# Rescheduling the router's selection, the next expert's weight splits and the Gelu table load around the start of the expert phase

A Trainium2 kernel in raw Bass, reviewed for correctness before it was run.

## The reference

~~~python
import numpy as np
import jax
import jax.numpy as jnp
def _softmax(x, axis=-1):
    return jax.nn.softmax(x, axis=axis)
def _gelu(x):
    return jax.nn.gelu(x, approximate=True)
def _silu(x):
    return jax.nn.silu(x)
def _sigmoid(x):
    return jax.nn.sigmoid(x)
def _layernorm(x, axis=-1, eps=1e-05):
    m = jnp.mean(x, axis=axis, keepdims=True)
    v = jnp.var(x, axis=axis, keepdims=True)
    return (x - m) / jnp.sqrt(v + eps)
def _scatter_add(tgt, idx, src, axis=0):
    return tgt.at[idx].add(src)
def _segment_sum(src, seg, n):
    return jax.ops.segment_sum(src, seg, n)
kernel_name = 'mk_flamingo_gated_d1_seqx_r4_1cbab5'
def setup_inputs(seed: int=0):
    np.random.seed(seed)
    _w = jnp.asarray
    def _rec_inputs():
        import jax
        import jax.numpy as jnp
        _rk = jax.random.key(seed)
        x = -0.0002928 + 1 * jax.random.normal(jax.random.fold_in(_rk, 1), (2, 1024, 256), jnp.float32)
        _lenS = 1024 - jax.random.randint(jax.random.fold_in(_rk, 7), (2,), 0, max(1, 1024 // 4) + 1, jnp.int32)
        _lenS2 = 64 - jax.random.randint(jax.random.fold_in(_rk, 8), (2,), 0, max(1, 64 // 4) + 1, jnp.int32)
        _ctx_1024P = jax.random.normal(jax.random.fold_in(_rk, 11), (2, 16, 256), jnp.float32)
        _ctx_1024c = jax.random.dirichlet(jax.random.fold_in(_rk, 511), 0.3 * jnp.ones((16,), jnp.float32), (2, 64))
        _ctx_1024t = jnp.einsum('bsk,bkd->bsd', _ctx_1024c, _ctx_1024P)
        _ctx_1024t = _ctx_1024t * jax.lax.rsqrt(jnp.mean(jnp.square(_ctx_1024t)) + 1e-12) * 0.953939
        ctx_1024 = -1.39393e-06 + 0.999914 * (_ctx_1024t + 0.3 * jax.random.normal(jax.random.fold_in(_rk, 611), (2, 64, 256), jnp.float32))
        _g = jax.random.normal(jax.random.fold_in(_rk, 9001), (2, 1), jnp.float32)
        _g = jnp.sign(_g) * jnp.maximum(jnp.abs(_g), 1.0) + (_g == 0) * 1.0
        g_xattn = _g[0]
        g_ffn = _g[1]
        return (x, ctx_1024, g_xattn, g_ffn)
    x, ctx_1024, g_xattn, g_ffn = _rec_inputs()
    def _L0_xattn_setup():
        import jax, jax.numpy as jnp
        import numpy as np
        B, N, D_MODEL, H, DH = (2, 512, 256, 16, 64)
        SCALE = DH ** (-0.5)
        key = jax.random.key(seed)
        ks = jax.random.split(key, 6)
        def lin(k, fan_in, shape):
            return jax.random.normal(k, shape, dtype=jnp.float32) / np.sqrt(fan_in)
        return {'x': jax.random.normal(ks[0], (B, N, D_MODEL), dtype=jnp.float32), 'context': jax.random.normal(ks[1], (B, N, D_MODEL), dtype=jnp.float32), 'Wq': lin(ks[2], D_MODEL, (D_MODEL, H * DH)), 'Wk': lin(ks[3], D_MODEL, (D_MODEL, H * DH)), 'Wv': lin(ks[4], D_MODEL, (D_MODEL, H * DH)), 'Wo': lin(ks[5], H * DH, (H * DH, D_MODEL)), 'bo': jnp.zeros((D_MODEL,), dtype=jnp.float32)}
    _L0_xattn_all = _L0_xattn_setup()
    _L0_xattn_in = {k: v for k, v in _L0_xattn_all.items() if k in ('Wq', 'Wk', 'Wv', 'Wo', 'bo')}
    del _L0_xattn_all
    def _L0_ffn_setup():
        import jax, jax.numpy as jnp
        import numpy as np
        B, T, H = (8, 512, 256)
        F = 1024
        E = 8
        TOP_K = 2
        key = jax.random.key(seed)
        ks = jax.random.split(key, 6)
        s_h = 1.0 / np.sqrt(H)
        s_f = 1.0 / np.sqrt(F)
        return {'hidden_states': jax.random.normal(ks[0], (B, T, H), dtype=jnp.float32), 'gate_w': jax.random.uniform(ks[1], (H, E), minval=-s_h, maxval=s_h, dtype=jnp.float32), 'w1': jax.random.uniform(ks[2], (E, H, F), minval=-s_h, maxval=s_h, dtype=jnp.float32), 'b1': jax.random.uniform(ks[3], (E, F), minval=-s_h, maxval=s_h, dtype=jnp.float32), 'w2': jax.random.uniform(ks[4], (E, F, H), minval=-s_f, maxval=s_f, dtype=jnp.float32), 'b2': jax.random.uniform(ks[5], (E, H), minval=-s_f, maxval=s_f, dtype=jnp.float32)}
    _L0_ffn_all = _L0_ffn_setup()
    _L0_ffn_in = {k: v for k, v in _L0_ffn_all.items() if k in ('gate_w', 'w1', 'b1', 'w2', 'b2')}
    del _L0_ffn_all
    return {'x': x, 'ctx_1024': ctx_1024, 'g_xattn': g_xattn, 'g_ffn': g_ffn, 'L0_xattn_Wq': _L0_xattn_in['Wq'], 'L0_xattn_Wk': _L0_xattn_in['Wk'], 'L0_xattn_Wv': _L0_xattn_in['Wv'], 'L0_xattn_Wo': _L0_xattn_in['Wo'], 'L0_xattn_bo': _L0_xattn_in['bo'], 'L0_ffn_gate_w': _L0_ffn_in['gate_w'], 'L0_ffn_w1': _L0_ffn_in['w1'], 'L0_ffn_b1': _L0_ffn_in['b1'], 'L0_ffn_w2': _L0_ffn_in['w2'], 'L0_ffn_b2': _L0_ffn_in['b2']}
def reference(x, ctx_1024, g_xattn, g_ffn, L0_xattn_Wq, L0_xattn_Wk, L0_xattn_Wv, L0_xattn_Wo, L0_xattn_bo, L0_ffn_gate_w, L0_ffn_w1, L0_ffn_b1, L0_ffn_w2, L0_ffn_b2):
    import jax
    import jax.numpy as jnp
    def _L0_xattn_ref(x, context, Wq, Wk, Wv, Wo, bo):
        import jax, jax.numpy as jnp
        import numpy as np
        B, N, D_MODEL, H, DH = (2, 512, 256, 16, 64)
        SCALE = DH ** (-0.5)
        b, n, _ = x.shape
        m = context.shape[1]
        q = (x @ Wq).reshape(b, n, H, DH)
        k = (context @ Wk * SCALE).reshape(b, m, H, DH)
        v = (context @ Wv).reshape(b, m, H, DH)
        scores = jnp.einsum('bihd,bjhd->bhij', q, k)
        attn = jax.nn.softmax(scores, axis=-1)
        out = jnp.einsum('bhij,bjhd->bihd', attn, v)
        out = out.reshape(b, n, H * DH)
        return out @ Wo + bo
    def _L0_ffn_ref(hidden_states, gate_w, w1, b1, w2, b2):
        import jax, jax.numpy as jnp
        import numpy as np
        B, T, H = (8, 512, 256)
        F = 1024
        E = 8
        TOP_K = 2
        b, t, h = hidden_states.shape
        seq_rep = hidden_states.mean(axis=1)
        router_logits = seq_rep @ gate_w
        probs = jax.nn.softmax(router_logits.astype(jnp.float32), axis=-1)
        top_w, top_i = jax.lax.top_k(probs, TOP_K)
        top_w = top_w / top_w.sum(axis=-1, keepdims=True)
        top_w = top_w.astype(hidden_states.dtype)
        combine = jnp.zeros((b, E), dtype=hidden_states.dtype)
        combine = combine.at[jnp.arange(b)[:, None], top_i].set(top_w)
        out = jnp.zeros_like(hidden_states)
        for e in range(E):
            hmid = jax.nn.gelu(jnp.einsum('bth,hf->btf', hidden_states, w1[e]) + b1[e], approximate=False)
            y = jnp.einsum('btf,fh->bth', hmid, w2[e]) + b2[e]
            out = out + combine[:, e][:, None, None] * y
        return out
    x = x + jnp.tanh(g_xattn[0]) * _L0_xattn_ref(_layernorm(x, axis=-1), ctx_1024, L0_xattn_Wq, L0_xattn_Wk, L0_xattn_Wv, L0_xattn_Wo, L0_xattn_bo)
    x = x + jnp.tanh(g_ffn[0]) * _L0_ffn_ref(_layernorm(x, axis=-1), L0_ffn_gate_w, L0_ffn_w1, L0_ffn_b1, L0_ffn_w2, L0_ffn_b2)
    return x
_drawn_inputs = setup_inputs
def setup_inputs(seed=0):
    import zlib
    import numpy as np
    out = dict(_drawn_inputs(seed))
    spreads = {'L0_xattn_bo': (0.0, 0.1)}
    factors = {'L0_ffn_b1': 7.112, 'L0_ffn_b2': 5.272}
    for name, (base, spread) in spreads.items():
        noise = np.random.default_rng([zlib.crc32(name.encode()), seed]).standard_normal(out[name].shape)
        drawn = base * np.exp(spread * noise) if base else spread * noise
        out[name] = jnp.asarray(drawn.astype(out[name].dtype))
    for name, factor in factors.items():
        out[name] = (out[name] * factor).astype(out[name].dtype)
    return out
~~~

## The kernel before

This version passed the check below.

Parts that the change does not touch are left out, as marked.

~~~python
import concourse.bass as bass
from concourse import mybir
from contextlib import ExitStack
def gated_cross_attention_moe_kernel(nc, x, ctx_tokens, g_xattn, g_ffn, Wq, Wk, Wv, Wo, bo,
                                     gate_w, w1, b1, w2, b2, out):
    f32 = mybir.dt.float32
    f32r = mybir.dt.float32r
    u32 = mybir.dt.uint32
    i32 = mybir.dt.int32
    ALU = mybir.AluOpType
    ACT = mybir.ActivationFunctionType
    AX = mybir.AxisListType.X
    ds = bass.ds
    P = 128
    B, S, D = x.shape
    M = ctx_tokens.shape[1]
    HD = Wq.shape[1]
    DH = 64
    H = HD // DH
    E, _, F = w1.shape
    TOP = 2
    NT = B * S // P
    TB = S // P
    KD = D // P
    NP = HD // P
    NF = F // P
    HM = H * M
    CH = 512
    NCH = S // CH
    BANK = 512
    NQ = B * TOP
    SCALE = DH ** -0.5
    EPS = 1e-5
    LEAD, LAG = 2, 3
# ... lines 35 to 67 left out
    row = place("row", [1, 16, E])
    idx = place("idx", [1, B, E], u32)
    hot = place("hot", [1, TOP + 1, E])
    hotT = place("hotT", [E, TOP + 1])
    ones_row = place("ones_row", [1, P])
    iota_row = place("iota_row", [1, E])
    b1sel = place("b1sel", [P, B, NF, TOP])
    b2sel = place("b2sel", [P, B, KD])
    swt = place("swt", [P, NQ])
    bo_row = place("bo_row", [1, D])
    bo_parts = place("bo_parts", [1, 2 * D], f32r)
    one_r = place("one_r", [1, P], f32r)
    first = [cursor[0]]
    wq_sb = place("wq_sb", [P, KD, HD], at=first)
    wk_sb = place("wk_sb", [P, KD, HD], at=first)
    wv_sb = place("wv_sb", [P, KD, HD], at=first)
    wo_sb = place("wo_sb", [P, NP, D], at=first)
    wqT = place("wqT", [P, NP, D], at=first)
    kbd = place("kbd", [P, NP, B, P], at=first)
    vbd = place("vbd", [P, NP, B, P], at=first)
    ctx_sb = place("ctx_sb", [P, D], at=first)
    ctxT = place("ctxT", [P, KD, P], at=first)
    first2 = [cursor[0]]
    stage_w1 = [place("stage_w1_0", [P, KD, F], at=first2)]
    stage_w2 = [place("stage_w2_0", [P, NF, D], at=first2)]
    w1_hi = [place("w1_hi_0", [P, KD, F], f32r, at=first2)]
    w1_lo = [place("w1_lo_0", [P, KD, F], f32r, at=first2)]
    w2_hi = [place("w2_hi_0", [P, NF, D], f32r, at=first2)]
    w2_lo = [place("w2_lo_0", [P, NF, D], f32r, at=first2)]
    first3 = [first2[0]]
    oT = place("oT", [P, KD, S], at=first2)
# ... lines 99 to 123 left out
    assert second2[0] <= third[0] and third[0] <= second[0]
    def as_f32(ap):
        return ap.bitcast(f32)
    stack = ExitStack()
    with stack:
        ps = stack.enter_context(nc.psum_tensor("ps", [P, 8, BANK], f32))
        def sem(name):
            return stack.enter_context(nc.semaphore(name))
# ... lines 132 to 151 left out
                             "hotT_done", "hotT_ready", "sel_done", "sel_ready"))
        staged_w1 = [sem("staged_w1_0"), sem("staged_w1_1")]
        staged_w2 = [sem("staged_w2_0"), sem("staged_w2_1")]
        w_hi_done, w_lo_done = sem("w_hi_done"), sem("w_lo_done")
        h_done, gelu_done, hhi_ready, hlo_ready, w2_done = (
            sem(n) for n in ("h_done", "gelu_done", "hhi_ready", "hlo_ready", "w2_done"))
        FREE_BANKS, FREE_GELS, FREE_SPLITS = 2, 2, 4
        PIECES0 = 4
        Y1_FROM = 5
        MEANS_AT, LOGITS_AT, PROBS_AT, SELECT_AT = 9, 10, 11, 12
        def y1_tiles(n):
            return range(TB + 2 * (n - Y1_FROM), TB + 2 * (n - Y1_FROM) + 2) if Y1_FROM <= n < Y1_FROM + TB // 2 else ()
        def over_chunks(eng, q, body):
            if q == 0:
                for c in range(NCH):
                    body(c)
            else:
                with eng.Fori(0, NCH) as c:
                    body(c)
        oT_ready, oTT_done, x2_done, stored = (
            sem(n) for n in ("oT_ready", "oTT_done", "x2_done", "stored"))
        groups = ([("ctxT", 0)] + [("kT", i) for i in range(2)] + [("wqT", i) for i in range(4)]
                  + [("A", i) for i in range(8)] + [("vT", i) for i in range(2)]
                  + [("VW", i) for i in range(8)])
        number = {g: n for n, g in enumerate(groups)}
        EARLY = number[("vT", 0)]
        GRP_BANK = {g: n % 8 if n < EARLY else 4 + (n - EARLY) % 3 for n, g in enumerate(groups)}
        GRP_BEFORE = {g: next((h for h in reversed(groups[:n]) if GRP_BANK[h] == GRP_BANK[g]), None)
# ... lines 180 to 182 left out
        for kind, i in groups:
            who = "act" if kind in ("kT", "wqT", "vT") and i % 2 == 0 else "dve"
            counts[who] += 1
            reader[(kind, i)] = (who, counts[who])
        def wait_group_read(eng, kind, i):
            who, n = reader[(kind, i)]
            eng.wait_ge(grp_act if who == "act" else grp_dve, n)
        LOGITS = [0, 6]
        STEPS = list(range(-LEAD, NT + LAG))
        Y_FROM = TB + LAG + 1
        ROUTE_AT = Y_FROM + TB // 2
        LOOP0, LOOP1 = LAG + 1, Y_FROM
        assert (LOOP1 - LOOP0) % 2 == 0 and ROUTE_AT == NT
        def run_steps(eng, step, value_groups=lambda: None, norm_begins=lambda: None, route=lambda: None,
                      before_last=lambda s: None):
            for s in STEPS:
# ... lines 199 to 223 left out
        def _(sp):
# ... lines 225 to 237 left out
            for q in range(NQ):
                b, slot = q // TOP, q % TOP
                if q < TOP:
                    sp.wait_ge(*((x1_done, 1) if slot == 0 else (out_done, NT)))
                else:
                    sp.wait_ge(w_lo_done, PIECES0 + 2 * NCH * NF * (q - TOP))
                sp.wait_ge(idx_ready, b + 1)
                e = sp.value_load(idx[0:1, b, slot:slot + 1], min_val=0, max_val=E - 1)
                sp.dma_start(stage_w1[slot][:, :, :],
                             w1[ds(e, 1), :, :].rearrange("o (k p) n -> p (o k) n", p=P)).then_inc(staged_w1[slot], 16)
                sp.dma_start(stage_w2[slot][:, :, :],
                             w2[ds(e, 1), :, :].rearrange("o (k p) n -> p (o k) n", p=P)).then_inc(staged_w2[slot], 16)
            with sp.Fori(0, NT // 2) as i:
                sp.wait_ge(x2_done, i + 1)
                sp.dma_start(out[ds(i * 2 * P, 2 * P), :].rearrange("(t p) d -> p t d", p=P),
                             xt[:, ds(i * 2, 2), :]).then_inc(stored, 16)
            sp.wait_ge(stored, 16 * (NT // 2))
        @block.gpsimd
        def _(pool):
# ... lines 257 to 263 left out
            for e in range(E):
                last = nc.gpsimd.memset(iota_row[:, e:e + 1], float(e))
            last.then_inc(rows_ready, 1)
            def step(s, par):
                t = s - 1
                if active(t):
# ... lines 270 to 272 left out
                    nc.gpsimd.tensor_tensor(pr, pr, rs[:, q, :].unsqueeze(2).broadcast_to([P, H, M]),
                                            ALU.mult).then_inc(mul_done, 1)
                t = s + LEAD
                if active(t):
# ... lines 277 to 281 left out
                    nc.gpsimd.tensor_tensor(xn[:, par, :], xn[:, par, :], rstd1[:, ds(t, 1)].broadcast_to([P, D]),
                                            ALU.mult).then_inc(xn_ready, 1)
            pool.wait_ge(ln_ready, 1)
            run_steps(pool, step)
            pool.wait_ge(ln_ready, 3)
            for t in range(TB, NT):
# ... lines 288 to 291 left out
                nc.gpsimd.tensor_tensor(yb[:, t % 2, :], yb[:, t % 2, :], rstd2[:, t:t + 1].broadcast_to([P, D]),
                                        ALU.mult).then_inc(y_ready, 1)
        @block.scalar
        def _(act):
            act.dma_start(gg[:, 0:1], g_xattn.rearrange("(o n) -> o n", o=1).broadcast_to([P, 1])).then_inc(ld_small, 16)
            act.dma_start(gg[:, 1:2], g_ffn.rearrange("(o n) -> o n", o=1).broadcast_to([P, 1])).then_inc(ld_small, 16)
            act.dma_start(bo_row[:, :], bo.rearrange("(o n) -> o n", o=1)).then_inc(ld_small, 16)
            act.dma_start(gate_sb[:, :, :], gate_w.rearrange("(k p) e -> p k e", p=P)).then_inc(ld_small, 16)
            def y_high(t, bank, c0, until):
                act.wait_ge(yT_done, until)
                for k in range(KD):
                    last = nc.scalar.activation(yT_hi[:, k, t * P:(t + 1) * P],
                                                ps[:, bank, c0 + k * P:c0 + (k + 1) * P],
                                                ACT.Copy, accum_out=ysum[:, k, t:t + 1])
                last.then_inc(yhi_ready, 1)
            def route(b):
                act.wait_ge(route_sub, b + 1)
                nc.scalar.activation(row[:, 2, :], row[:, 1, :], ACT.Exp).then_inc(route_exp, 1)
            def group(kind, i):
                n = number[(kind, i)]
                bank = ps[:, GRP_BANK[(kind, i)], :]
                if kind in ("kT", "vT") and i % 2 == 0:
                    act.wait_ge(grp_done, n + 1)
                    act.wait_ge(zeros_ready, 3)
                    dst = kbd if kind == "kT" else vbd
                    for h in range(2):
                        r = slice(h * DH, (h + 1) * DH)
                        last = nc.scalar.activation(
                            dst[r, 4 * i:4 * i + 4, :, h * M:(h + 1) * M],
                            bank[r, :].rearrange("p (m b j) -> p m b j", m=4, b=B), ACT.Copy,
                            scale=SCALE if kind == "kT" else 1.0)
                    last.then_inc(grp_act, 1)
                if kind == "wqT" and i % 2 == 0:
                    act.wait_ge(grp_done, n + 1)
                    nc.scalar.activation(wqT[:, 2 * i:2 * i + 2, :],
# ... lines 327 to 340 left out
            nc.scalar.activation(tg[:, :], gg[:, :], ACT.Tanh).then_inc(tanh_done, 1)
            def value_groups():
                act.wait_ge(tanh_done, 1)
                for g in groups[EARLY:]:
                    group(*g)
            def step(s, par):
                t = s - 2
                if active(t):
# ... lines 349 to 367 left out
                    nc.scalar.activation(xT_hi[:, q, :, :], ps[:, 7, 0:D].rearrange("p (k i) -> p k i", k=KD),
                                         ACT.Copy).then_inc(xhi_ready, 1)
                t = s
                if active(t):
                    act.wait_ge(max_done, t + 1)
                    wait_pos(act, pT_done, 2 * (t - 1))
                    for h in range(H // 2, H):
                        c0 = h * M
                        last = nc.scalar.activation(sx[:, par, c0:c0 + M], ps[:, 2 * par + 1, c0 - BANK:c0 - BANK + M],
                                                    ACT.Exp, bias=mx[:, par, h:h + 1],
                                                    accum_out=sm[:, par, h:h + 1])
                    last.then_inc(head_done, 1)
            run_steps(act, step, value_groups, route=lambda: route(0))
            act.wait_ge(staged_w1[0], 16)
            for half in range(2):
                cols = slice(half * F // 2, (half + 1) * F // 2)
                nc.scalar.activation(w1_hi[0][:, :, cols], stage_w1[0][:, :, cols], ACT.Copy).then_inc(w_hi_done, 1)
            act.wait_ge(staged_w2[0], 16)
            act.wait_ge(sel_ready, 1)
            for half in range(2):
                rows = slice(half * NF // 2, (half + 1) * NF // 2)
                nc.scalar.activation(w2_hi[0][:, rows, :], stage_w2[0][:, rows, :], ACT.Copy,
                                     scale=swt[:, 0:1]).then_inc(w_hi_done, 1)
            def finish(b, chunks):
                act.wait_ge(w2_done, (b + 1) * TOP * NCH * NF + FREE_SPLITS)
                for c in chunks:
                    if b > 0:
                        act.wait_ge(oTT_done, (b - 1) * (TB // 2) + (c + 1) * (TB // 2 // NCH))
                    for d in range(KD):
                        nc.scalar.activation(oT[:, d, c * CH:(c + 1) * CH], ps[:, 2 * c + d, :], ACT.Identity,
                                             bias=b2sel[:, b, d:d + 1]).then_inc(oT_ready, 1)
            act.sem_inc(gelu_done, FREE_BANKS)
            for q in range(NQ):
                b, slot = q // TOP, q % TOP
                if slot == 0 and b > 0:
                    finish(b - 1, range(NCH))
                if slot == TOP - 1 and b + 1 < B:
                    act.wait_ge(sel_ready, b + 2)
                def chunk(c):
                    for f in range(NF):
                        n = (c + q * NCH) * NF + f
                        act.wait_ge(h_done, n + 1)
                        act.wait_ge(hlo_ready, n + 1)
                        nc.scalar.activation(gel[:, f % 2, :], ps[:, 4 + f % 2, :], ACT.Gelu,
                                             bias=b1sel[:, b, f, slot:slot + 1]).then_inc(gelu_done, 1)
                        if q + 1 < NQ:
                            nxt = 1 - slot
                            if f == 0:
                                act.wait_ge(w2_done, q * NCH * NF + FREE_SPLITS)
                                act.wait_ge(staged_w1[nxt], ((q + 1) // TOP + 1) * 16)
                                act.wait_ge(staged_w2[nxt], ((q + 1) // TOP + 1) * 16)
                            nc.scalar.activation(w1_hi[nxt][:, ds(c, 1), f * P:(f + 1) * P],
                                                 stage_w1[nxt][:, ds(c, 1), f * P:(f + 1) * P],
                                                 ACT.Copy).then_inc(w_hi_done, 1)
                            nc.scalar.activation(w2_hi[nxt][:, f, ds(c * P, P)], stage_w2[nxt][:, f, ds(c * P, P)],
                                                 ACT.Copy, scale=swt[:, q + 1:q + 2]).then_inc(w_hi_done, 1)
                        if q == 0:
                            for t in y1_tiles(n):
                                y_high(t, 6 + t % 2, 0, t + 1)
                            if n == PROBS_AT:
                                route(1)
                over_chunks(act, q, chunk)
            finish(B - 1, range(NCH))
        @block.vector
        def _(dve):
            ln = [0]
            def link(ins):
# ... lines 435 to 457 left out
            def x_stats(b, parts=range(4)):
                if 0 in parts:
                    dve.wait_ge(ld_x[b], 16)
                    with dve.Fori(0, TB // 4) as i:
                        for j in range(4):
                            t = i * 4 + (b * TB + j)
                            nc.vector.bn_stats(stats1[:, ds(t, 1), :].rearrange("p o s -> p (o s)"),
                                               xt[:, ds(t, 1), :].rearrange("p o d -> p (o d)")).then_inc(stats_done, 1)
                    dve.wait_ge(stats_done, (b + 1) * TB)
                norm(b, mean1, rstd1, parts)
                if 3 in parts:
                    dve.sem_inc(ln_ready, 1)
            def group(kind, i):
# ... lines 471 to 492 left out
                if kind == "A":
# ... lines 494 to 497 left out
                    nc.vector.tensor_tensor(view[1], bank.rearrange("p (m b x) -> p m b x", m=2, b=B),
                                            as_f32(view[0]), ALU.subtract).then_inc(grp_dve, 1)
                if kind == "VW":
                    dve.wait_ge(grp_hi, 8 + i + 1)
# ... lines 502 to 505 left out
            for g in groups[:EARLY]:
                group(*g)
            def value_groups():
                dve.wait_ge(tanh_done, 1)
                nc.vector.tensor_scalar(bo_parts[:, 0:D], bo_row[:, :], tg[0:1, 0:1], None, ALU.mult).then_inc(tgbo_ready, 1)
                dve.wait_ge(tgbo_ready, 1)
                nc.vector.scalar_tensor_tensor(bo_parts[:, D:2 * D], bo_row[:, :], tg[0:1, 0:1],
                                               as_f32(bo_parts[:, 0:D]), ALU.mult, ALU.subtract).then_inc(tgbo_ready, 1)
                dve.wait_ge(rows_ready, 1)
                nc.vector.tensor_copy(one_r[:, :], ones_row[:, :]).then_inc(tgbo_ready, 1)
                for g in groups[EARLY:]:
                    group(*g)
            def step(s, par):
                t = s - LAG
                if active(t):
# ... lines 521 to 525 left out
                    dve.wait_ge(x1_done, t + 1)
                    nc.vector.bn_stats(stats2[:, ds(t, 1), :].rearrange("p o s -> p (o s)"), tile).then_inc(stats_done, 1)
                t = s - 2
                if active(t):
# ... lines 530 to 553 left out
                if active(t):
                    q = (par + 1) % 2
                    dve.wait_ge(xhi_ready, t + 1)
                    nc.vector.tensor_tensor(xT_lo[:, q, :, :], ps[:, 7, 0:D].rearrange("p (k i) -> p k i", k=KD),
                                            as_f32(xT_hi[:, q, :, :]), ALU.subtract).then_inc(xlo_ready, 1)
                t = s
                if active(t):
# ... lines 561 to 571 left out
            def y_tile(t, done):
                wait_pos(dve, yT_done, done)
                nc.vector.tensor_scalar(yb[:, t % 2, :], xt[:, t, :], mean2[:, t:t + 1], rstd2[:, t:t + 1],
                                        ALU.subtract, ALU.mult).then_inc(y_ready, 1)
            def y_low(t, bank, c0, until):
                dve.wait_ge(yhi_ready, until)
                nc.vector.tensor_tensor(yT_lo[:, :, t * P:(t + 1) * P],
                                        ps[:, bank, c0:c0 + D].rearrange("p (k i) -> p k i", k=KD),
                                        as_f32(yT_hi[:, :, t * P:(t + 1) * P]), ALU.subtract).then_inc(ylo_ready, 1)
            def norm_begins():
                dve.wait_ge(stats_done, NT + TB)
# ... lines 583 to 585 left out
            def route_means(b):
                link(nc.vector.tensor_reduce(rep[:, :, b:b + 1], ysum[:, :, b * TB:(b + 1) * TB], AX, ALU.add))
                nc.vector.tensor_scalar(rep[:, :, b:b + 1], rep[:, :, b:b + 1], 1.0 / S, None,
                                        ALU.mult).then_inc(rep_ready, 1)
            def route_max(b):
                dve.wait_ge(logits_done, b + 1)
                lg = ps[0:1, LOGITS[b], 0:E]
                link(nc.vector.tensor_reduce(row[:, 10, 0:1], lg, AX, ALU.max))
                nc.vector.tensor_scalar(row[:, 1, :], lg, row[:, 10, 0:1], None, ALU.subtract).then_inc(route_sub, 1)
            def route_probs(b):
                dve.wait_ge(route_exp, b + 1)
                link(nc.vector.tensor_reduce(row[:, 11, 0:1], row[:, 2, :], AX, ALU.add))
# ... lines 598 to 600 left out
                nc.vector.max_index(idx[:, b, :], row[:, 4, :], row[:, 3, :]).then_inc(idx_ready, 1)
            def route_shares(b):
                link(nc.vector.tensor_tensor(row[:, 7, 0:1], row[:, 4, 0:1], row[:, 4, 1:2], ALU.add))
                dve.wait_ge(idx_ready, b + 1)
                nc.vector.tensor_copy(row[:, 6, :], idx[:, b, :])
                link(nc.vector.reciprocal(row[:, 8, 0:1], row[:, 7, 0:1]))
                link(nc.vector.tensor_scalar(row[:, 9, 0:TOP], row[:, 4, 0:TOP], row[:, 8, 0:1], None, ALU.mult))
                link(nc.vector.tensor_scalar(row[:, 13, 0:TOP], row[:, 9, 0:TOP], tg[0:1, 1:2], None, ALU.mult))
                for slot in range(TOP):
                    last = nc.vector.tensor_scalar(hot[:, slot, :], iota_row[:, :], row[:, 6, slot:slot + 1],
                                                   None, ALU.is_equal)
                link(last)
                link(nc.vector.tensor_scalar(hot[:, TOP, :], hot[:, 0, :], row[:, 13, 0:1], None, ALU.mult))
                nc.vector.scalar_tensor_tensor(hot[:, TOP, :], hot[:, 1, :], row[:, 13, 1:2], hot[:, TOP, :],
                                               ALU.mult, ALU.add).then_inc(hot_ready, 1)
            def route_read(b):
                dve.wait_ge(hotT_done, b + 1)
                nc.vector.tensor_copy(hotT[:, :], ps[0:E, LOGITS[b], 16:16 + TOP + 1]).then_inc(hotT_ready, 1)
            def route_picked(b):
                dve.wait_ge(sel_done, b + 1)
                sel = ps[:, LOGITS[b] + 1, :]
                nc.vector.tensor_copy(b1sel[:, b, :, :], sel[:, 0:NF * TOP].rearrange("p (f q) -> p f q", q=TOP))
                nc.vector.tensor_copy(b2sel[:, b, :], sel[:, 32:32 + KD])
                link(nc.vector.tensor_copy(swt[:, b * TOP:(b + 1) * TOP], sel[:, 64:64 + TOP]))
                dve.sem_inc(sel_ready, 1)
            def route_first():
                route_means(0)
                route_max(0)
                route_probs(0)
                route_shares(0)
            def before_last(s):
                if s == ROUTE_AT + 1:
                    route_read(0)
                if s == NT + LAG - 1:
                    route_picked(0)
                    for half in range(2):
                        cols = slice(half * F // 2, (half + 1) * F // 2)
                        dve.wait_ge(w_hi_done, half + 1)
                        nc.vector.tensor_tensor(w1_lo[0][:, :, cols], stage_w1[0][:, :, cols],
                                                as_f32(w1_hi[0][:, :, cols]), ALU.subtract).then_inc(w_lo_done, 1)
            run_steps(dve, step, value_groups, norm_begins, route_first, before_last)
            for half in range(2):
                rows = slice(half * NF // 2, (half + 1) * NF // 2)
                dve.wait_ge(w_hi_done, 2 + half + 1)
                nc.vector.scalar_tensor_tensor(w2_lo[0][:, rows, :], stage_w2[0][:, rows, :], swt[:, 0:1],
                                               as_f32(w2_hi[0][:, rows, :]), ALU.mult,
                                               ALU.subtract).then_inc(w_lo_done, 1)
            def along_expert_0(n):
# ... lines 649 to 652 left out
                if n == 3:
                    dve.sem_inc(ln_ready, 1)
                for t in y1_tiles(n):
                    y_low(t, 6 + t % 2, 0, t + 1)
                if n == MEANS_AT:
                    route_means(1)
                if n == LOGITS_AT:
                    route_max(1)
                if n == PROBS_AT:
                    route_probs(1)
                if n == SELECT_AT:
                    route_shares(1)
            def second_residual(pair):
                tiles = xt[:, 2 * pair:2 * pair + 2, :]
                dve.wait_ge(oTT_done, pair + 1)
                nc.vector.tensor_tensor(tiles, ps[:, 6 + pair % 2, :].rearrange("p (t d) -> p t d", t=2), tiles,
                                        ALU.add).then_inc(x2_done, 1)
            dve.sem_inc(hlo_ready, FREE_GELS)
            for q in range(NQ):
                b, slot = q // TOP, q % TOP
                def chunk(c):
                    for f in range(NF):
                        n = (c + q * NCH) * NF + f
                        dve.wait_ge(gelu_done, n + 1 + FREE_BANKS)
                        dve.wait_ge(w2_done, n + 1)
                        nc.vector.tensor_copy(h_hi[:, f % 4, :], gel[:, f % 2, :]).then_inc(hhi_ready, 1)
                        dve.wait_ge(hhi_ready, n + 1)
                        nc.vector.tensor_tensor(h_lo[:, f % 4, :], gel[:, f % 2, :], as_f32(h_hi[:, f % 4, :]),
                                                ALU.subtract).then_inc(hlo_ready, 1)
                        if q + 1 < NQ:
                            nxt = 1 - slot
                            dve.wait_ge(w_hi_done, PIECES0 + n * 2 + 1)
                            nc.vector.tensor_tensor(w1_lo[nxt][:, ds(c, 1), f * P:(f + 1) * P],
                                                    stage_w1[nxt][:, ds(c, 1), f * P:(f + 1) * P],
                                                    as_f32(w1_hi[nxt][:, ds(c, 1), f * P:(f + 1) * P]),
                                                    ALU.subtract).then_inc(w_lo_done, 1)
                            dve.wait_ge(w_hi_done, PIECES0 + n * 2 + 2)
                            nc.vector.scalar_tensor_tensor(w2_lo[nxt][:, f, ds(c * P, P)],
                                                           stage_w2[nxt][:, f, ds(c * P, P)], swt[:, q + 1:q + 2],
                                                           as_f32(w2_hi[nxt][:, f, ds(c * P, P)]), ALU.mult,
                                                           ALU.subtract).then_inc(w_lo_done, 1)
                        if q == 0:
                            along_expert_0(n)
                over_chunks(dve, q, chunk)
                if q == 0:
                    route_read(1)
                    route_picked(1)
                if q == TOP:
                    second_residual(0)
                    second_residual(1)
            for pair in range(2, NT // 2):
                second_residual(pair)
        @block.tensor
        def _(pe):
            mm = nc.tensor.matmul
            pe.wait_ge(ident_ready, 1)
            def three(acc, hi_w, lo_w, hi_x, lo_x, start, stop):
                mm(acc, hi_w, hi_x, start=start, stop=False)
                mm(acc, hi_w, lo_x, start=False, stop=False)
                return mm(acc, lo_w, hi_x, start=False, stop=stop)
            def group(kind, i):
                n = number[(kind, i)]
# ... lines 715 to 721 left out
                if kind in ("kT", "vT"):
                    w_sb = wk_sb if kind == "kT" else wv_sb
                    pe.wait_ge(ld_wk if kind == "kT" else ld_wv, 16)
                    wait_group_read(pe, "ctxT", 0)
                    for m in range(4):
# ... lines 727 to 754 left out
            wait_group_read(pe, "A", 7)
            def value_groups():
                for g in groups[EARLY:]:
                    group(*g)
            def step(s, par):
                t = s - 2
                if active(t):
                    pe.wait_ge(mul_done, t + 1)
                    for half in range(2):
                        wait_pos(pe, plo_ready, 2 * t + half - 1)
                        for m in range(4):
                            c0 = (4 * half + m) * P
                            last = nc.tensor.transpose(ps[:, 4 + half, m * P:(m + 1) * P],
                                                       sx[:, par, c0:c0 + P], ident[:, :])
                        last.then_inc(pT_done, 1)
                for y in norm_tiles(s):
                    pe.wait_ge(xlo_ready, min(s + 1, NT))
                    y_transpose(y, 7, y % 2 * D)
                t = s
                if active(t):
                    pe.wait_ge(xlo_ready, t + 1)
                    wait_pos(pe, sub_done, t - 1)
                    wait_pos(pe, head_done, t - 1)
                    boff = (t // TB) * HM
                    for c in range(2):
                        for k in range(KD):
                            lo, hi = xT_lo[:, par, k, :], xT_hi[:, par, k, :]
                            wh, wl = (w[:, k, ds(boff + c * BANK, BANK)] for w in (a_hi, a_lo))
                            last = three(ps[:, 2 * par + c, :], hi, lo, wh, wl, k == 0, k == KD - 1)
                    last.then_inc(scores_done, 1)
# ... lines 785 to 795 left out
                if active(t):
# ... lines 797 to 801 left out
                    for m in range(NP):
# ... lines 803 to 806 left out
                        last = mm(ps[:, 6, 0:D], pT_lo[:, par, m, :],
                                  vw[:, ds(bm + m, 1), 0:D].rearrange("p o n -> p (o n)"),
                                  start=False, stop=(m == NP - 1))
                    last.then_inc(out_done, 1)
            def y_transpose(t, bank, c0):
# ... lines 812 to 815 left out
                last.then_inc(yT_done, 1)
            def route(b):
                pe.wait_ge(rep_ready, b + 1)
                for k in range(KD):
                    last = mm(ps[0:1, LOGITS[b], 0:E], rep[:, k, b:b + 1], gate_sb[:, k, :],
                              start=(k == 0), stop=(k == KD - 1))
                last.then_inc(logits_done, 1)
            def route_select(b):
                pe.wait_ge(hot_ready, b + 1)
                for r in range(TOP + 1):
                    last = mm(ps[0:E, LOGITS[b], 16 + r:17 + r], hot[:, r, :], ones_row[0:1, 0:1],
                              start=True, stop=True)
                last.then_inc(hotT_done, 1)
                pe.wait_ge(hotT_ready, b + 1)
                pe.wait_ge(ld_b12, 32)
                sel = ps[:, LOGITS[b] + 1, :]
                for f in range(NF):
                    mm(sel[:, f * TOP:(f + 1) * TOP], b1_sb[:, f * P:(f + 1) * P], hotT[:, 0:TOP], start=True, stop=True)
                for k in range(KD):
                    mm(sel[:, 32 + k:33 + k], b2_sb[:, k * P:(k + 1) * P], hotT[:, TOP:TOP + 1], start=True, stop=True)
                mm(sel[:, 64:64 + TOP], ones_row[:, :], row[:, 13, 0:TOP], start=True, stop=True).then_inc(sel_done, 1)
            def route_first():
                pe.wait_ge(sub_done, NT - 1)
                pe.wait_ge(head_done, NT - 1)
                pe.wait_ge(ylo_ready, TB)
                route(0)
            def before_last(s):
                if s == ROUTE_AT + 1:
                    route_select(0)
            run_steps(pe, step, value_groups, route=route_first, before_last=before_last)
            pe.wait_ge(sub_done, NT)
            pe.wait_ge(head_done, NT)
# ... lines 848 to 850 left out
            def first_layer(q, c, f):
                slot, n = q % TOP, (c + q * NCH) * NF + f
                tok = (c + q // TOP * NCH) * CH
                pe.wait_ge(gelu_done, n + 1)
# ... lines 855 to 859 left out
            def second_layer(q, c, f):
                slot, n = q % TOP, (c + q * NCH) * NF + f
                if f == 0 and q >= TOP:
                    pe.wait_ge(oT_ready, q // TOP * NCH * KD)
                pe.wait_ge(hlo_ready, n + 1 + FREE_GELS)
                for d in range(KD):
# ... lines 866 to 880 left out
            def along_expert_0(n):
                for t in y1_tiles(n):
                    if t == TB:
                        pe.wait_ge(x1_done, NT)
                        pe.wait_ge(xlo_ready, NT)
                        pe.wait_ge(ylo_ready, TB)
                    if t >= TB + 2:
                        pe.wait_ge(ylo_ready, t - 1)
                    y_transpose(t, 6 + t % 2, 0)
                if n == LOGITS_AT:
                    pe.wait_ge(ylo_ready, NT)
                    route(1)
            for q in range(NQ):
                b, slot = q // TOP, q % TOP
                def chunk(c):
                    if q > 0:
                        pe.wait_ge(w_lo_done, q * (2 * NCH * NF) + PIECES0)
                    for f in range(NF):
                        if q == 0 and c == 0 and f % (NF // 2) == 0:
                            pe.wait_ge(w_lo_done, f // (NF // 2) + 1)
                        first_layer(q, c, f)
                        if q == 0:
                            along_expert_0(c * NF + f)
                        if q == 0 and c == 0 and f == 2:
                            pe.wait_ge(w_lo_done, PIECES0)
                        if f >= 2:
                            second_layer(q, c, f - 2)
                    second_layer(q, c, NF - 2)
                    second_layer(q, c, NF - 1)
                over_chunks(pe, q, chunk)
                if q == 0:
                    route_select(1)
                if q == TOP:
                    back(0)
                    back(1)
            for pair in range(2, NT // 2):
                back(pair)
_INS = ["x", "ctx_1024", "g_xattn", "g_ffn", "L0_xattn_Wq", "L0_xattn_Wk", "L0_xattn_Wv", "L0_xattn_Wo",
        "L0_xattn_bo", "L0_ffn_gate_w", "L0_ffn_w1", "L0_ffn_b1", "L0_ffn_w2", "L0_ffn_b2"]
def kernel(**inputs):
    import numpy as _np
    import concourse.bacc as _bacc
    from concourse import mybir as _mybir
    from concourse.bass_utils import run_bass_kernel_spmd as _run
    nc = _bacc.Bacc("TRN2", target_bir_lowering=False, num_devices=1)
    arrays, args = {}, []
    for name in _INS:
        a = _np.ascontiguousarray(inputs[name])
        arrays[f"in_{name}_dram"] = a
        args.append(nc.dram_tensor(f"in_{name}_dram", a.shape, _mybir.dt.from_np(a.dtype), kind="ExternalInput").ap())
    shape = inputs["x"].shape
    out = nc.dram_tensor("out_0_dram", (shape[0] * shape[1], shape[2]), _mybir.dt.float32,
# ... lines 933 to 937 left out
~~~

## The change

The change takes latency out of the hand-over from attention to the experts. Batch 0's routing is cut into shorter pieces spread over the last attention steps, and batch 1's selection moves from after expert 0 into its iterations 13 and 14. Expert 1's weight splitting moves out of expert 0's first chunk and runs two pieces per iteration in the second chunk, so its DMA has longer to land. A one-element Gelu on the Scalar engine brings the activation table in before the first real Gelu.

~~~diff
--- before.py
+++ after.py
@@ -76,8 +76,9 @@
     swt = place("swt", [P, NQ])
     bo_row = place("bo_row", [1, D])
     bo_parts = place("bo_parts", [1, 2 * D], f32r)
     one_r = place("one_r", [1, P], f32r)
+    warm = place("warm", [1, 1])
     first = [cursor[0]]
     wq_sb = place("wq_sb", [P, KD, HD], at=first)
     wk_sb = place("wk_sb", [P, KD, HD], at=first)
     wv_sb = place("wv_sb", [P, KD, HD], at=first)
@@ -160,8 +161,14 @@
         Y1_FROM = 5
         MEANS_AT, LOGITS_AT, PROBS_AT, SELECT_AT = 9, 10, 11, 12
         def y1_tiles(n):
             return range(TB + 2 * (n - Y1_FROM), TB + 2 * (n - Y1_FROM) + 2) if Y1_FROM <= n < Y1_FROM + TB // 2 else ()
+        def pieces(q, c, f):
+            if q + 1 == NQ:
+                return []
+            if q > 0:
+                return [(c, f)]
+            return [(i // NF, i % NF) for i in range(2 * f, 2 * f + 2)] if c > 0 else []
         def over_chunks(eng, q, body):
             if q == 0:
                 for c in range(NCH):
                     body(c)
@@ -306,8 +313,9 @@
                 last.then_inc(yhi_ready, 1)
             def route(b):
                 act.wait_ge(route_sub, b + 1)
                 nc.scalar.activation(row[:, 2, :], row[:, 1, :], ACT.Exp).then_inc(route_exp, 1)
+            act.wait_ge(rows_ready, 1)
             def group(kind, i):
                 n = number[(kind, i)]
                 bank = ps[:, GRP_BANK[(kind, i)], :]
                 if kind in ("kT", "vT") and i % 2 == 0:
@@ -376,9 +384,12 @@
                         last = nc.scalar.activation(sx[:, par, c0:c0 + M], ps[:, 2 * par + 1, c0 - BANK:c0 - BANK + M],
                                                     ACT.Exp, bias=mx[:, par, h:h + 1],
                                                     accum_out=sm[:, par, h:h + 1])
                     last.then_inc(head_done, 1)
-            run_steps(act, step, value_groups, route=lambda: route(0))
+            def before_last(s):
+                if s == ROUTE_AT + 1:
+                    nc.scalar.activation(warm[:, :], ones_row[:, 0:1], ACT.Gelu)
+            run_steps(act, step, value_groups, route=lambda: route(0), before_last=before_last)
             act.wait_ge(staged_w1[0], 16)
             for half in range(2):
                 cols = slice(half * F // 2, (half + 1) * F // 2)
                 nc.scalar.activation(w1_hi[0][:, :, cols], stage_w1[0][:, :, cols], ACT.Copy).then_inc(w_hi_done, 1)
@@ -409,18 +420,18 @@
                         act.wait_ge(h_done, n + 1)
                         act.wait_ge(hlo_ready, n + 1)
                         nc.scalar.activation(gel[:, f % 2, :], ps[:, 4 + f % 2, :], ACT.Gelu,
                                              bias=b1sel[:, b, f, slot:slot + 1]).then_inc(gelu_done, 1)
-                        if q + 1 < NQ:
+                        for pc, pf in pieces(q, c, f):
                             nxt = 1 - slot
-                            if f == 0:
+                            if pf == 0:
                                 act.wait_ge(w2_done, q * NCH * NF + FREE_SPLITS)
                                 act.wait_ge(staged_w1[nxt], ((q + 1) // TOP + 1) * 16)
                                 act.wait_ge(staged_w2[nxt], ((q + 1) // TOP + 1) * 16)
-                            nc.scalar.activation(w1_hi[nxt][:, ds(c, 1), f * P:(f + 1) * P],
-                                                 stage_w1[nxt][:, ds(c, 1), f * P:(f + 1) * P],
+                            nc.scalar.activation(w1_hi[nxt][:, ds(pc, 1), pf * P:(pf + 1) * P],
+                                                 stage_w1[nxt][:, ds(pc, 1), pf * P:(pf + 1) * P],
                                                  ACT.Copy).then_inc(w_hi_done, 1)
-                            nc.scalar.activation(w2_hi[nxt][:, f, ds(c * P, P)], stage_w2[nxt][:, f, ds(c * P, P)],
+                            nc.scalar.activation(w2_hi[nxt][:, pf, ds(pc * P, P)], stage_w2[nxt][:, pf, ds(pc * P, P)],
                                                  ACT.Copy, scale=swt[:, q + 1:q + 2]).then_inc(w_hi_done, 1)
                         if q == 0:
                             for t in y1_tiles(n):
                                 y_high(t, 6 + t % 2, 0, t + 1)
@@ -625,12 +636,12 @@
                 dve.sem_inc(sel_ready, 1)
             def route_first():
                 route_means(0)
                 route_max(0)
-                route_probs(0)
-                route_shares(0)
             def before_last(s):
                 if s == ROUTE_AT + 1:
+                    route_probs(0)
+                    route_shares(0)
                     route_read(0)
                 if s == NT + LAG - 1:
                     route_picked(0)
                     for half in range(2):
@@ -661,8 +672,12 @@
                 if n == PROBS_AT:
                     route_probs(1)
                 if n == SELECT_AT:
                     route_shares(1)
+                if n == SELECT_AT + 1:
+                    route_read(1)
+                if n == SELECT_AT + 2:
+                    route_picked(1)
             def second_residual(pair):
                 tiles = xt[:, 2 * pair:2 * pair + 2, :]
                 dve.wait_ge(oTT_done, pair + 1)
                 nc.vector.tensor_tensor(tiles, ps[:, 6 + pair % 2, :].rearrange("p (t d) -> p t d", t=2), tiles,
@@ -678,26 +693,23 @@
                         nc.vector.tensor_copy(h_hi[:, f % 4, :], gel[:, f % 2, :]).then_inc(hhi_ready, 1)
                         dve.wait_ge(hhi_ready, n + 1)
                         nc.vector.tensor_tensor(h_lo[:, f % 4, :], gel[:, f % 2, :], as_f32(h_hi[:, f % 4, :]),
                                                 ALU.subtract).then_inc(hlo_ready, 1)
-                        if q + 1 < NQ:
-                            nxt = 1 - slot
-                            dve.wait_ge(w_hi_done, PIECES0 + n * 2 + 1)
-                            nc.vector.tensor_tensor(w1_lo[nxt][:, ds(c, 1), f * P:(f + 1) * P],
-                                                    stage_w1[nxt][:, ds(c, 1), f * P:(f + 1) * P],
-                                                    as_f32(w1_hi[nxt][:, ds(c, 1), f * P:(f + 1) * P]),
+                        for pc, pf in pieces(q, c, f):
+                            nxt, i = 1 - slot, (pc + q * NCH) * NF + pf
+                            dve.wait_ge(w_hi_done, PIECES0 + i * 2 + 1)
+                            nc.vector.tensor_tensor(w1_lo[nxt][:, ds(pc, 1), pf * P:(pf + 1) * P],
+                                                    stage_w1[nxt][:, ds(pc, 1), pf * P:(pf + 1) * P],
+                                                    as_f32(w1_hi[nxt][:, ds(pc, 1), pf * P:(pf + 1) * P]),
                                                     ALU.subtract).then_inc(w_lo_done, 1)
-                            dve.wait_ge(w_hi_done, PIECES0 + n * 2 + 2)
-                            nc.vector.scalar_tensor_tensor(w2_lo[nxt][:, f, ds(c * P, P)],
-                                                           stage_w2[nxt][:, f, ds(c * P, P)], swt[:, q + 1:q + 2],
-                                                           as_f32(w2_hi[nxt][:, f, ds(c * P, P)]), ALU.mult,
+                            dve.wait_ge(w_hi_done, PIECES0 + i * 2 + 2)
+                            nc.vector.scalar_tensor_tensor(w2_lo[nxt][:, pf, ds(pc * P, P)],
+                                                           stage_w2[nxt][:, pf, ds(pc * P, P)], swt[:, q + 1:q + 2],
+                                                           as_f32(w2_hi[nxt][:, pf, ds(pc * P, P)]), ALU.mult,
                                                            ALU.subtract).then_inc(w_lo_done, 1)
                         if q == 0:
                             along_expert_0(n)
                 over_chunks(dve, q, chunk)
-                if q == 0:
-                    route_read(1)
-                    route_picked(1)
                 if q == TOP:
                     second_residual(0)
                     second_residual(1)
             for pair in range(2, NT // 2):
@@ -766,8 +778,10 @@
                             c0 = (4 * half + m) * P
                             last = nc.tensor.transpose(ps[:, 4 + half, m * P:(m + 1) * P],
                                                        sx[:, par, c0:c0 + P], ident[:, :])
                         last.then_inc(pT_done, 1)
+                if isinstance(s, int) and s == ROUTE_AT + 1:
+                    route_pick(0)
                 for y in norm_tiles(s):
                     pe.wait_ge(xlo_ready, min(s + 1, NT))
                     y_transpose(y, 7, y % 2 * D)
                 t = s
@@ -825,8 +839,9 @@
                 for r in range(TOP + 1):
                     last = mm(ps[0:E, LOGITS[b], 16 + r:17 + r], hot[:, r, :], ones_row[0:1, 0:1],
                               start=True, stop=True)
                 last.then_inc(hotT_done, 1)
+            def route_pick(b):
                 pe.wait_ge(hotT_ready, b + 1)
                 pe.wait_ge(ld_b12, 32)
                 sel = ps[:, LOGITS[b] + 1, :]
                 for f in range(NF):
@@ -889,8 +904,12 @@
                     y_transpose(t, 6 + t % 2, 0)
                 if n == LOGITS_AT:
                     pe.wait_ge(ylo_ready, NT)
                     route(1)
+                if n == SELECT_AT + 1:
+                    route_select(1)
+                if n == SELECT_AT + 2:
+                    route_pick(1)
             for q in range(NQ):
                 b, slot = q // TOP, q % TOP
                 def chunk(c):
                     if q > 0:
@@ -907,10 +926,8 @@
                             second_layer(q, c, f - 2)
                     second_layer(q, c, NF - 2)
                     second_layer(q, c, NF - 1)
                 over_chunks(pe, q, chunk)
-                if q == 0:
-                    route_select(1)
                 if q == TOP:
                     back(0)
                     back(1)
             for pair in range(2, NT // 2):
~~~

## The check

The check is the build for the chip, then a run in the instruction-level simulator with its race detector on. The run must end, and the outputs must be finite and agree with the reference within bounds. The ways it can end:

A. it passes
B. a data race: two accesses to the same memory (SBUF, PSUM or DRAM) that nothing orders, a PSUM bank conflict among them
C. a semaphore race: a wait that different increments can meet, or an increment or clear that is not ordered with a wait and can change what the wait sees
D. deadlock or hang: instructions wait on each other for ever, whether the build finds the cycle, the simulator stops, or the run times out
E. NaN or inf turns up in an output or on the way
F. wrong values: finite, but they differ from the reference by more than the check allows
G. a read of memory that was never written or still holds another tile's data, or an access out of bounds
H. the build refuses the kernel: no space, an operand or instruction that the hardware rules do not allow, or a check of the builder such as low-precision accumulation
I. the chip stops the program with an error

## The review, before the run

Sizes: NT=16, TB=8, NF=8, NCH=2, NQ=4, ROUTE_AT=16. The last steps are 17 and 18, and expert 0 has n=0..15.

**Batch 0 routing, steps 16 to 18 (cyclic waits).**
- At 16 DVE does means and max, PE does logits, and ACT does Exp.
- At 17 DVE runs `route_probs(0)`, `route_shares(0)`, `route_read(0)`. PE runs `route_select(0)`, then step 17's transposes, then `route_pick(0)`.
- PE's transposes for t=15 wait for `plo_ready` 29 and 30. DVE's step 16 supplies 30, so they do not need DVE's step 17.
- `route_pick(0)` needs `hotT_ready` 1, which DVE gives before its own step 17. DVE's step 17 then needs `pT_done` and `out_done`, and PE can reach both. No cycle.
- This rests on `before_last(s)` running before `step(s)`. That code is not shown. A hook acting at `s == NT + LAG - 1` and named so makes sense only in that order. This place deserves the least trust.

**PSUM banks.**
- Batch 0 uses banks 0 and 1. Their last score tile is t=14, and `route_first` waits for `sub_done` and `head_done` at NT-1.
- Expert 0 reuses these banks only after `w_lo_done`, which follows `route_picked(0)` on DVE.
- Batch 1 uses banks 6 and 7. Their y tiles end with `pe.wait_ge(ylo_ready, NT)` at n=10. Expert 0's layers use banks 4 and 5 and banks 0 to 3.
- The next writers of 6 and 7 are `back(0)` and `back(1)`. They follow ACT's wait on `sel_ready` 2 and the later `oT_ready`.

**Batch 1 routing inside expert 0.**
- PE at n=13 waits for `hot_ready` 2, given at the end of DVE's n=12.
- DVE's n=12 needs Gelu 12, whose `first_layer(12)` is done. It also needs `w2_done` 13, which is nine second layers after the four free credits. PE has issued second layers 0..10 by then.
- DVE's n=13 needs Gelu 13 and ten second layers. `first_layer(13)` precedes `route_select(1)`, so both hold.
- At n=14 `route_pick(1)` needs only DVE's n=13. DVE's n=14 needs eleven second layers, and twelve are issued. No cycle.

**Weight pieces.**
- For q=0, c=1, `range(2 * f, 2 * f + 2)` covers i=0..15 once, in the same order on ACT and DVE.
- DVE waits for `PIECES0 + i * 2 + 1` and `+ 2`. ACT's count is 4+2i+1 and 4+2i+2, so they match.
- `w_lo_done` reaches 4+32=36, which is what PE waits for at q=1 and SP at q=3.
- `pf == 0` occurs at i=0 and i=8, so the staging waits precede the first read.
- For q>0 `pieces` returns before comparing the loop register, and the indices are unchanged. q=3 gives an empty list.

**Small buffers.**
- `hot`: batch 1's write follows the `hotT_done` wait in `route_read(0)`.
- `hotT` and `row[:, 13]`: both are rewritten only after `sel_done` 1, seen in `route_picked(0)`.
- `route_picked(1)` now runs while ACT reads `b1sel[:, 0, ...]` and `swt[:, 1:2]`. It writes `b1sel[:, 1]`, `b2sel[:, 1]` and `swt[:, 2:4]`, which are disjoint bytes.
- ACT still waits for `sel_ready` 2 before q=1 reads `swt[:, 2:3]`. DVE's own read is covered by `link`.

**Warm-up Gelu.**
- It reads `ones_row`, ordered by the new `act.wait_ge(rows_ready, 1)`. That is the same condition DVE uses before its own read.
- `warm` has its own four bytes and no other access. The shift keeps fp32 alignment.
- No attention Exp follows it at steps 17 or 18. The pool's row memsets should not depend on ACT, though some pool lines are hidden.

**Numerics.** No formula, scale or dtype changes. `max_index`, the shares and the splits keep their operands.

Chances: A 89%, B 3%, C 1%, D 4%, E 0.5%, F 1%, G 0.5%, H 1%, I 0%.

Forecast: A

## The result

The version passed the check.

## Which parts matter

Each of these was run through the same check:

- the change without its part at lines 310 to 380 (from `def group(kind, i):`) of the kernel before: passed the check
- the change without its part at lines 665 to 692 (from `def second_residual(pair):`) of the kernel before: deadlocked ("DeadlockException: Deadlock detected! / simulate(): machine quiescent with 29 timeline(s) still parked — deadlock: /   core 0 I-170: parked on SemWait { wait: SyncWait { sync_type: semaphore, id: 149, ant_name: Some("idx_ready"), wait_mode: sem_ge_imm, wait_value: Some(2), wait_reg: None }, receive_overhead_ns: 0 }")

## Why

The change moves work on several engines together, and each move keeps producer and consumer in step. Counts use NF=8, NCH=2, NT=16, FREE_BANKS=2, FREE_GELS=2, FREE_SPLITS=4, PIECES0=4.

**Weight pieces.** Both engines loop over `for pc, pf in pieces(q, c, f):`. In expert 0 the list is empty for c=0, and for c=1 it gives i=0..15 once, in order. ACT's 32 increments follow its first four, so piece i brings `w_hi_done` to 5+2i and then 6+2i. DVE waits for `PIECES0 + i * 2 + 1` and `PIECES0 + i * 2 + 2`, the same numbers. `w_lo_done` ends at 36, which is PE's wait at q=1 and SP's at q=3.

The run without the DVE part (lines 665 to 692) decides how tight this is; it deadlocked. In it DVE keeps the old loop while ACT has the new one.
- DVE at n=0 has published its split, so `hlo_ready` is 2+1=3. It then waits for `w_hi_done` 5.
- ACT first raises `w_hi_done` past 4 at its n=8. Before that, ACT at n=3 waits for `hlo_ready` 4, which DVE gives at n=1.
- DVE's n=0 wait stands before its n=1, and ACT's n=3 wait stands before its n=8. Each holds what the other needs.

The printed wait, `idx_ready` at 2, is downstream. DVE raises it to 2 in `route_probs(1)` at n=11, never reached. By the code the parked engine is SP at q=2, whose earlier wait, `w_lo_done` 4, is already met. The message shows one of 29 parked timelines and names no engine.

By its line range that run also lacks the new `route_read(1)` and `route_picked(1)`, while the old calls after `over_chunks` stay deleted. That would hang later, but the stall at n=0 comes first.

**Batch 1's selection.** DVE's `route_read(1)` at n=13 waits for PE's `route_select(1)`, also at n=13. PE waits there for `hot_ready` 2, from DVE's n=12. DVE's n=13 needs `w2_done` 14, ten second layers beyond the four credits. PE has issued layers 0..10, eleven, before its hook at n=13. At n=14 DVE needs eleven and PE has issued twelve.

A small slip would break it (not run): leaving PE's whole old `route_select(1)`, picks included, after `over_chunks` at q=0. DVE would stop at n=13 with `hlo_ready` at 16. PE's second layer 14, which comes before the old call, needs 17, given by DVE at n=14.

**Batch 0's selection.** PE runs `route_select(0)` in `before_last`, then step 17's transposes, then `route_pick(0)`. DVE's `route_read(0)` supplies `hotT_ready` from its own step-17 hook. Bank 1, which `route_pick(0)` writes, last held scores of t=14, and `pe.wait_ge(sub_done, NT - 1)` with the matching `head_done` wait covers their readers. The race detector reported nothing.

**Early `route_picked(1)`.** It writes `swt[:, 2:4]` and the b=1 parts of `b1sel` and `b2sel` while ACT reads `swt[:, 1:2]` and b=0: disjoint bytes. ACT still waits for `sel_ready` 2 at q=1 before it scales by `swt[:, 2:3]`.

**Warm Gelu.** `warm` has no reader, and the read of `ones_row` follows `act.wait_ge(rows_ready, 1)`. The change without this part passed too, so it matters at most for time.

Not settled: the call order of `before_last` and `step` is in lines left out; no printed line shows it, and the pass fits it. No timing is shown.

## On a chip

The pass says nothing about whether the warm Gelu saves time: the Trainium skill's page "ScalarE: Activation LUTs" prices a switch of table set at about 2.7 µs and lists the gelu set apart from the exp sets, and by the code batch 1's Exp at n=11 still falls among the Gelus. No chip run or timing is shown.

## The review in hindsight

The forecast was right. The deciding steps were the counts: "ACT's count is 4+2i+1 and 4+2i+2, so they match" for the weight pieces, and the second-layer counts against `w2_done` at n=12 to 14. The deadlock with the DVE part left out, traced above, shows that ACT's move of the pieces needs DVE's.

The review gave least trust to the order of `before_last(s)` and `step(s)`. That was reasoned from the hook at `s == NT + LAG - 1`, and the pass agrees with it.

One thin spot: the review checked that the new schedules match, but did not work out what a mismatch would do. Comparing `hlo_ready` 3 after DVE's n=0 with ACT's wait for 4 at n=3 would have shown that moving the pieces on ACT alone stops expert 0 within its first iterations.

## What to carry to other kernels

When a producer's pieces move to later iterations, check that each per-piece wait of a consumer moves by the same rule, for instance through one shared helper as `pieces` does here. Then check the feedback semaphore too: a consumer left on the old schedule can starve the producer before it reaches the new place, as the run without the DVE part showed. The wait a deadlock message prints may be far downstream, so count back to the first engine that stopped.
